# Selective-scan cross-attention followed by a top-6 routed mixture-of-experts feed-forward layer

A Trainium2 kernel in raw Bass, and a series of changes to it. Each change is traced through the code, then its result is given.

For each of 4 batches the kernel projects and convolves a context, runs a 16-state selective scan in 8 chunks of two states, gates and adds the residual, then routes tokens to 32 experts plus 2 shared ones over 47 weight tiles in 24 pairs. The helper `run` emits all steps of batch 0 first; its loop then interleaves the 24 FFN pairs of batch `i` with the steps of batch `i + 1`. The tensor engine multiplies into PSUM, the scalar engine evaluates exp, ln and relu, the vector engine does elementwise work and scans, gpsimd folds the chunk products, and the sync engine loads inputs and stores `ot`. Explicit semaphores order the work across engines: their counts scale with the batch, and the class `Steps` counts most same-engine dependencies.

## The inputs

The reference program's inputs, by name, type and shape:

~~~text
x: float32 [4, 256, 256]
ctx_1024: float32 [4, 256, 128]
L0_xattn_in_proj_w: float32 [256, 128]
L0_xattn_conv_w: float32 [256, 4]
L0_xattn_conv_b: float32 [256]
L0_xattn_x_proj_w: float32 [40, 256]
L0_xattn_dt_proj_w: float32 [256, 8]
L0_xattn_dt_proj_b: float32 [256]
L0_xattn_A_log: float32 [256, 16]
L0_xattn_D: float32 [256]
L0_ffn_sw1: float32 [2, 256, 176]
L0_ffn_sb1: float32 [2, 176]
L0_ffn_sw2: float32 [2, 176, 256]
L0_ffn_sb2: float32 [2, 256]
L0_ffn_rw1: float32 [32, 256, 176]
L0_ffn_rb1: float32 [32, 176]
L0_ffn_rw2: float32 [32, 176, 256]
L0_ffn_rb2: float32 [32, 256]
L0_ffn_router_w: float32 [256, 32]
L0_ffn_router_b: float32 [32]
~~~

## The kernel

This version passes the check below.

~~~python
from contextlib import ExitStack
import concourse.bass as bass
from concourse import mybir
F32 = mybir.dt.float32
BF16 = mybir.dt.bfloat16
ALU = mybir.AluOpType
ACT = mybir.ActivationFunctionType
AX = mybir.AxisListType
P = 128
B, L, DX = 4, 256, 256
DC_IN = 128
KD = DX // P
NS, DR, KC = 16, 8, 4
NR, NSH, HID, TOPK = 32, 2, 176, 6
NT_R = NR * HID // P
NT = -(-(NR + NSH) * HID // P)
NP = (NT + 1) // 2
NC = NS // 2
EPS = 1e-5
LOWEST = -3.0e38
HUGE = 3.0e38
WCH = 4
PAR = {}
_at = 0
for _name, _n in (("win", DX), ("xbc", KD * 3 * 2 * NS), ("xdt", KD * DR), ("cw", KD * KC), ("cb", KD), ("dtb", KD),
                  ("alog", KD * NS), ("dd", KD), ("rw", KD * NR), ("rb", NR), ("b1", NT), ("ident", P)):
    PAR[_name] = (_at, _at + _n)
    _at += _n
NPAR = _at
STEPS = [("xin", 0), ("conv", 0), ("u", 1), ("xdbl", 2), ("split", 2), ("dt", 3), ("delta", 3), ("zgate", 4)]
STEPS += [(("chunk", c), 4 + (c * 14) // 8) for c in range(NC)]
STEPS += [("x1", 18), ("mean", 19), ("centre", 19), ("var", 20), ("norm", 20), ("logits", 21), ("gates", 21),
          ("turn", 23)]
def xattn_ffn_kernel(nc: bass.Bass, xT_d, xr_d, ctx_d, par_d, small_d, wall_d, selg_d, selbc_d, out_d):
    ctx = ExitStack()
    with ctx:
        def sb(name, shape, dt=F32):
            return ctx.enter_context(nc.sbuf_tensor(name, shape, dt))
        def ps(name, shape, dt=F32):
            return ctx.enter_context(nc.psum_tensor(name, shape, dt))
        def sem(name):
            return ctx.enter_context(nc.semaphore(name))
        xT = sb("xT", [P, KD, B, L])
        xr = sb("xr", [P, KD, B, DX])
        ctxT = sb("ctxT", [P, B, L])
        par = sb("par", [P, NPAR])
        small = sb("small", [NR + NSH, 2 * DX])
        wall = sb("wall", [P, NT, 4 * P])
        selg = sb("selg", [3 * NR, NT_R, P], BF16)
        selbc = sb("selbc", [3 * 2 * NS, 2 * NS, P], BF16)
        def pv(name):
            return par[:, PAR[name][0]:PAR[name][1]]
        win, cb, dtb, dd, rb, b1, ident = (pv(n) for n in ("win", "cb", "dtb", "dd", "rb", "b1", "ident"))
        xbc = pv("xbc").rearrange("p (k m) -> p k m", k=KD)
        xdt = pv("xdt").rearrange("p (k m) -> p k m", k=KD)
        cw = pv("cw").rearrange("p (k m) -> p k m", k=KD)
        rw = pv("rw").rearrange("p (k m) -> p k m", k=KD)
        dtw = small[0:DR, 0:DX]
        b2x = small[:, DX:2 * DX]
        identb = sb("identb", [P, P], BF16)
        meanw = sb("meanw", [P, P])
        aneg = sb("aneg", [P, KD * NS])
        epsc = sb("epsc", [P, 1])
        st6 = sb("st6", [P, KD * B, 6])
        mv = sb("mv", [P, KD, B, 2])
        rs1 = sb("rs1", [P, KD, B, 1])
        t1 = sb("t1", [P, KD, B, 1])
        cv = sb("cv", [P, KD, L])
        e1 = sb("e1", [P, KD, L])
        rec = sb("rec", [P, KD, L])
        u = sb("u", [P, KD, L])
        bcx = sb("bcx", [96, L])
        bcr = sb("bcr", [96, L])
        bcm = sb("bcm", [96, L], BF16)
        bcs = sb("bcs", [96, L], BF16)
        dtl = sb("dtl", [DR, L])
        v, sp = rec, e1
        delta = sb("delta", [P, KD, L])
        du = sb("du", [P, KD, L])
        zz = cv
        sz = sb("sz", [P, KD, L])
        dA = sb("dA", [P, KD, 2 * L])
        bu = sb("bu", [P, KD, 2 * L])
        pr = sb("pr", [P, KD, 2 * L])
        ya = sb("ya", [P, KD, 2 * L])
        y = sb("y", [P, KD, L])
        x1 = sb("x1", [P, 2, KD, L])
        xc = sb("xc", [P, KD, L])
        sq = y
        r2 = sb("r2", [P, L])
        n1 = sb("n1", [P, L])
        n2 = sb("n2", [P, L])
        xs = sb("xs", [P, KD, L])
        xn = sb("xn", [P, 2, KD, L])
        lg = sb("lg", [P, 2, NR + 2])
        m8 = sb("m8", [P, 2, 8])
        nm = sb("nm", [P, 2])
        sink = sb("sink", [P, 1])
        rep = sb("rep", [P, 2, NR + 2])
        ex = sb("ex", [P, 2, NR])
        mask = sb("mask", [P, 2, NR])
        em = sb("em", [P, 2, NR])
        sm = sb("sm", [P, 2])
        rsm = sb("rsm", [P, 2])
        g34 = sb("g34", [P, 2, NR + NSH])
        gr = sb("gr", [P, 2, NR])
        g3 = sb("g3", [P, 2, 3, NR], BF16)
        gst = sb("gst", [3 * NR, 2, L], BF16)
        gT = sb("gT", [NR + NSH, L])
        r = sb("r", [P, 2, 2, L])
        hg = sb("hg", [P, 2, 2, L])
        ot = sb("ot", [P, KD, L])
        z = [ps(f"z{i}", [P, 2, L]) for i in range(2)]
        gb = [ps(f"gb{i}", [P, 2, L]) for i in range(2)]
        acc = ps("acc", [P, KD, L])
        bb = ps("bb", [P, 2, L])
        cc = ps("cc", [P, 2, L])
        misc = ps("misc", [P, 2, L])
        miscb = misc[:].rearrange("p a b -> p (a b)").bitcast(BF16)
        ld_ctx, ld_par, ld_xr, ld_xT, ld_sel, ld_selg = (sem(n) for n in
                                                         ("ld_ctx", "ld_par", "ld_xr", "ld_xT", "ld_sel", "ld_selg"))
        ld_w = [sem(f"ld_w{i}") for i in range(-(-NT // WCH))]
        dve_step, act_step, pool_step = sem("dve_step"), sem("act_step"), sem("pool_step")
        aexp_done, aneg_done, const_done = sem("aexp_done"), sem("aneg_done"), sem("const_done")
        var1_done, ln1_done, rstd1_done = sem("var1_done"), sem("ln1_done"), sem("rstd1_done")
        names = ["xin_done", "conv_done", "econv_done", "u_done", "xdbl_done", "dtl_done", "bcs_done", "dt_done",
                 "v_done", "sp_done", "delta_done", "zz_done", "ez_done", "b_ready", "c_ready", "bu_done", "da_ready",
                 "scan_done", "prod_done", "y_folded", "x1_done", "xs_done", "mean_done", "xc_done", "sq_done", "var_done", "r2_done",
                 "xn_done", "logits_done", "nm_done", "ex_done", "g3_done", "turned", "gates_done",
                 "z_ready", "relu_done", "hg_done", "acc_done", "ot_done", "stored", "bn_done"]
        S = {n: sem(n) for n in names}
        block = ctx.enter_context(nc.Block())
        class Steps:
            def __init__(self, eng, s):
                self.eng, self.s, self.n, self.per, self.base = eng, s, 0, 0, 0
            def start(self, b):
                if self.per == 0 and self.n:
                    self.per = self.n
                assert self.per == 0 or self.n == self.per
                self.n, self.base = 0, b * self.per
            def did(self, ins):
                ins.then_inc(self.s, 1)
                self.n += 1
            def wait(self):
                self.eng.wait_ge(self.s, self.base + self.n)
            def then(self, ins):
                self.did(ins)
                self.wait()
        def run(eng, ffn_pair, ffn_end, step):
            for name, _ in STEPS:
                step(name, 0)
            with eng.Fori(0, B - 1) as i:
                for p in range(NP):
                    if ffn_pair:
                        ffn_pair(i, p)
                    for name, at in STEPS:
                        if at == p:
                            step(name, i + 1)
                if ffn_end:
                    ffn_end(i)
            if ffn_pair:
                for p in range(NP):
                    ffn_pair(B - 1, p)
            if ffn_end:
                ffn_end(B - 1)
        @block.sync
        def _(eng):
            eng.dma_start(par[:], par_d).then_inc(ld_par, 16)
            eng.dma_start(ctxT[:], ctx_d).then_inc(ld_ctx, 16)
            eng.dma_start(small[:], small_d).then_inc(ld_par, 16)
            eng.dma_start(xr[:], xr_d).then_inc(ld_xr, 16)
            eng.dma_start(selbc[:], selbc_d).then_inc(ld_sel, 16)
            eng.dma_start(xT[:], xT_d).then_inc(ld_xT, 16)
            eng.dma_start(selg[:], selg_d).then_inc(ld_selg, 16)
            for i, s in enumerate(ld_w):
                a, e = i * WCH, min(NT, (i + 1) * WCH)
                eng.dma_start(wall[:, a:e, :], wall_d[:, a:e, :]).then_inc(s, 16)
            with eng.Fori(0, B) as i:
                eng.wait_ge(S["ot_done"], i + 1)
                eng.dma_start(out_d[:, :, i, :], ot[:]).then_inc(S["stored"], 16)
            eng.wait_ge(S["stored"], 16 * B)
        @block.tensor
        def _(pe):
            def step(name, b):
                if name == "xin":
                    if type(b) is int:
                        pe.wait_ge(ld_par, 32)
                        pe.wait_ge(ld_ctx, 16)
                    for k in range(KD):
                        mm = pe.matmul(misc[:, k, :], win[:, k * P:(k + 1) * P], ctxT[:, b, :], start=True, stop=True)
                    mm.then_inc(S["xin_done"], 1)
                elif name == "xdbl":
                    pe.wait_ge(S["u_done"], b + 1)
                    for k in range(KD):
                        pe.matmul(misc[0:96, 0, :], xbc[:, k, :], u[:, k, :], start=k == 0, stop=k == KD - 1)
                    for k in range(KD):
                        mm = pe.matmul(misc[0:DR, 1, :], xdt[:, k, :], u[:, k, :], start=k == 0, stop=k == KD - 1)
                    mm.then_inc(S["xdbl_done"], 1)
                elif name == "dt":
                    pe.wait_ge(S["dtl_done"], b + 1)
                    for k in range(KD):
                        mm = pe.matmul(misc[:, k, :], dtw[:, k * P:(k + 1) * P], dtl[:], start=True, stop=True)
                    mm.then_inc(S["dt_done"], 1)
                elif type(name) is tuple:
                    c = name[1]
                    if c == 0:
                        if type(b) is int:
                            pe.wait_ge(ld_sel, 16)
                        pe.wait_ge(S["bcs_done"], b + 1)
                    else:
                        pe.wait_ge(S["bu_done"], b * NC + c)
                    for j in range(2):
                        mm = pe.matmul(bb[:, j, :], selbc[:, 2 * c + j, :], bcs[:], start=True, stop=True)
                    mm.then_inc(S["b_ready"], 1)
                    if c:
                        pe.wait_ge(S["prod_done"], b * NC + c)
                    for j in range(2):
                        mm = pe.matmul(cc[:, j, :], selbc[:, NS + 2 * c + j, :], bcs[:], start=True, stop=True)
                    mm.then_inc(S["c_ready"], 1)
                elif name == "mean":
                    if type(b) is int:
                        pe.wait_ge(const_done, 3)
                    pe.wait_ge(S["x1_done"], b + 1)
                    for k in range(KD):
                        mm = pe.matmul(misc[:, 0, :], meanw[:], x1[:, b % 2, k, :], start=k == 0, stop=k == KD - 1)
                    mm.then_inc(S["mean_done"], 1)
                elif name == "var":
                    pe.wait_ge(S["sq_done"], b + 1)
                    for k in range(KD):
                        mm = pe.matmul(misc[:, 0, :], meanw[:], sq[:, k, :], start=k == 0, stop=k == KD - 1)
                    mm.then_inc(S["var_done"], 1)
                elif name == "logits":
                    pe.wait_ge(S["xs_done"], b + 1)
                    for t in range(2):
                        for k in range(KD):
                            mm = pe.matmul(misc[:, t, 0:NR], xs[:, k, t * P:(t + 1) * P], rw[:, k, :],
                                           start=k == 0, stop=k == KD - 1)
                    mm.then_inc(S["logits_done"], 1)
                elif name == "turn":
                    pe.wait_ge(S["g3_done"], b + 1)
                    for t in range(2):
                        pe.transpose(miscb[0:3 * NR, t * P:(t + 1) * P],
                                     g3[:, t].rearrange("p a b -> p (a b)"), identb[:])
                    for t in range(2):
                        mm = pe.transpose(misc[0:NR + NSH, 1, t * P:(t + 1) * P], g34[:, t, :], ident)
                    mm.then_inc(S["turned"], 1)
            def second_layer(b, p):
                pe.wait_ge(S["hg_done"], b * NP + p + 1)
                if p == 0:
                    pe.wait_ge(S["ot_done"], b)
                    for k in range(KD):
                        pe.matmul(acc[:, k, :], b2x[:, k * P:(k + 1) * P], gT[:], start=k == 0, stop=False,
                                  skip_group_check=True)
                for t in range(2 * p, min(2 * p + 2, NT)):
                    for k in range(KD):
                        mm = pe.matmul(acc[:, k, :], wall[:, t, (2 + k) * P:(3 + k) * P], hg[:, p % 2, t % 2, :],
                                       start=False, stop=t == NT - 1, skip_group_check=True)
                if p == NP - 1:
                    mm.then_inc(S["acc_done"], 1)
            def pair(b, p):
                if p == 0:
                    pe.wait_ge(S["gates_done"], b + 1)
                    pe.wait_ge(S["xn_done"], b + 1)
                    pe.wait_ge(ld_selg, 16)
                for t in range(2 * p, min(2 * p + 2, NT)):
                    if t % WCH == 0:
                        pe.wait_ge(ld_w[t // WCH], 16)
                    for k in range(KD):
                        mm = pe.matmul(z[p % 2][:, t % 2, :], wall[:, t, k * P:(k + 1) * P], xn[:, b % 2, k, :],
                                       start=k == 0, stop=k == KD - 1)
                    if t < NT_R:
                        mm = pe.matmul(gb[p % 2][:, t % 2, :], selg[:, t, :], gst[:, b % 2, :], start=True, stop=True)
                mm.then_inc(S["z_ready"], 1)
                if p:
                    second_layer(b, p - 1)
            run(pe, pair, lambda b: second_layer(b, NP - 1), step)
        @block.scalar
        def _(act):
            me = Steps(act, act_step)
            act.wait_ge(ld_par, 32)
            act.activation(aneg[:], pv("alog"), ACT.Exp).then_inc(aexp_done, 1)
            def step(name, b):
                if name == "xin":
                    me.start(b)
                    if type(b) is int:
                        act.wait_ge(var1_done, 1)
                        act.activation(t1[:], mv[:, :, :, 1:2], ACT.Ln, bias=epsc[:]).then_inc(ln1_done, 1)
                        act.wait_ge(ln1_done, 1)
                        act.activation(rs1[:], t1[:], ACT.Exp, scale=-0.5).then_inc(rstd1_done, 1)
                elif name == "conv":
                    act.wait_ge(S["conv_done"], b + 1)
                    act.activation(e1[:], cv[:], ACT.Exp, scale=-1.0).then_inc(S["econv_done"], 1)
                elif name == "delta":
                    act.wait_ge(S["v_done"], b + 1)
                    me.then(act.activation(sp[:], v[:], ACT.Abs))
                    me.then(act.activation(sp[:], sp[:], ACT.Exp, scale=-1.0))
                    act.activation(sp[:], sp[:], ACT.Ln, bias=1.0).then_inc(S["sp_done"], 1)
                elif name == "zgate":
                    act.wait_ge(S["zz_done"], b + 1)
                    act.activation(e1[:], zz[:], ACT.Exp, scale=-1.0).then_inc(S["ez_done"], 1)
                elif type(name) is tuple:
                    c = name[1]
                    if c == 0:
                        act.wait_ge(S["delta_done"], b + 1)
                        if type(b) is int:
                            act.wait_ge(aneg_done, 1)
                    for k in range(KD):
                        if c:
                            act.wait_ge(S["scan_done"], (b * NC + c - 1) * KD + k + 1)
                        for j in range(2):
                            n = k * NS + 2 * c + j
                            ins = act.activation(dA[:, k, j * L:(j + 1) * L], delta[:, k, :], ACT.Exp,
                                                 scale=aneg[:, n:n + 1])
                        ins.then_inc(S["da_ready"], 1)
                elif name == "centre":
                    act.wait_ge(S["xc_done"], b + 1)
                    act.activation(sq[:], xc[:], ACT.Square).then_inc(S["sq_done"], 1)
                elif name == "norm":
                    act.wait_ge(S["var_done"], b + 1)
                    me.then(act.activation(r2[:], misc[:, 0, :], ACT.Ln, bias=epsc[:]))
                    act.activation(r2[:], r2[:], ACT.Exp, scale=-0.5).then_inc(S["r2_done"], 1)
                elif name == "logits":
                    act.wait_ge(S["xs_done"], b + 1)
                    act.activation(xn[:, b % 2], xs[:], ACT.Copy).then_inc(S["xn_done"], 1)
                elif name == "gates":
                    act.wait_ge(S["nm_done"], b + 1)
                    for t in range(2):
                        ins = act.activation(ex[:, t, :], lg[:, t, 0:NR], ACT.Exp, bias=nm[:, t:t + 1])
                    ins.then_inc(S["ex_done"], 1)
                elif name == "turn":
                    act.wait_ge(S["turned"], b + 1)
                    act.activation(gst[:, b % 2, :], miscb[0:3 * NR, 0:L], ACT.Copy)
                    act.activation(gT[:], misc[0:NR + NSH, 1, :], ACT.Copy).then_inc(S["gates_done"], 1)
            def pair(b, p):
                act.wait_ge(S["z_ready"], b * NP + p + 1)
                for t in range(2 * p, min(2 * p + 2, NT)):
                    ins = act.activation(r[:, p % 2, t % 2, :], z[p % 2][:, t % 2, :], ACT.Relu, bias=b1[:, t:t + 1])
                ins.then_inc(S["relu_done"], 1)
            run(act, pair, None, step)
        @block.vector
        def _(dve):
            me = Steps(dve, dve_step)
            dve.memset(epsc[:], EPS).then_inc(const_done, 1)
            dve.memset(meanw[:], 1.0 / DX).then_inc(const_done, 1)
            dve.memset(lg[:], LOWEST)
            dve.memset(g34[:], 1.0 / NSH)
            dve.wait_ge(ld_par, 32)
            dve.tensor_copy(identb[:], ident).then_inc(const_done, 1)
            dve.wait_ge(aexp_done, 1)
            dve.tensor_scalar(aneg[:], aneg[:], -1.0, None, ALU.mult).then_inc(aneg_done, 1)
            def step(name, b):
                if name == "xin":
                    me.start(b)
                elif name == "conv":
                    dve.wait_ge(S["xin_done"], b + 1)
                    for k in range(KD):
                        me.did(dve.tensor_scalar(cv[:, k, :], misc[:, k, :], cw[:, k, KC - 1:KC], cb[:, k:k + 1],
                                                 ALU.mult, ALU.add))
                    for s in range(1, KC):
                        me.wait()
                        for k in range(KD):
                            ins = dve.scalar_tensor_tensor(cv[:, k, s:], misc[:, k, 0:L - s],
                                                           cw[:, k, KC - 1 - s:KC - s], cv[:, k, s:],
                                                           ALU.mult, ALU.add)
                            if s < KC - 1:
                                me.did(ins)
                    ins.then_inc(S["conv_done"], 1)
                    if type(b) is int:
                        dve.wait_ge(ld_xr, 16)
                        for n in range(KD * B):
                            ins = dve.bn_stats(st6[:, n, :], xr[:, n // B, n % B, :])
                        ins.then_inc(S["bn_done"], 1)
                        dve.wait_ge(S["bn_done"], 1)
                        for n in range(KD * B):
                            ins = dve.bn_aggr(mv[:, n // B, n % B, :], st6[:, n, :])
                        ins.then_inc(var1_done, 1)
                elif name == "u":
                    dve.wait_ge(S["econv_done"], b + 1)
                    me.then(dve.tensor_scalar(e1[:], e1[:], 1.0, None, ALU.add))
                    me.then(dve.reciprocal(rec[:], e1[:]))
                    dve.tensor_tensor(u[:], cv[:], rec[:], ALU.mult).then_inc(S["u_done"], 1)
                elif name == "split":
                    dve.wait_ge(S["xdbl_done"], b + 1)
                    me.did(dve.tensor_copy(bcx[:], misc[0:96, 0, :]))
                    dve.tensor_copy(dtl[:], misc[0:DR, 1, :]).then_inc(S["dtl_done"], 1)
                    me.wait()
                    me.then(dve.tensor_copy(bcs[:], bcx[:]))
                    me.then(dve.tensor_tensor(bcr[:], bcx[:], bcs[:], ALU.subtract))
                    me.then(dve.tensor_copy(bcm[:], bcr[:]))
                    dve.tensor_copy(bcs[32:64, :], bcm[32:64, :])
                    dve.tensor_tensor(bcs[64:96, :], bcr[64:96, :], bcm[64:96, :],
                                      ALU.subtract).then_inc(S["bcs_done"], 1)
                elif name == "delta":
                    dve.wait_ge(S["dt_done"], b + 1)
                    for k in range(KD):
                        ins = dve.tensor_scalar(v[:, k, :], misc[:, k, :], dtb[:, k:k + 1], None, ALU.add)
                    ins.then_inc(S["v_done"], 1)
                    dve.wait_ge(S["sp_done"], b + 1)
                    me.then(dve.scalar_tensor_tensor(delta[:], v[:], 0.0, sp[:], ALU.max, ALU.add))
                    dve.tensor_tensor(du[:], delta[:], u[:], ALU.mult).then_inc(S["delta_done"], 1)
                elif name == "zgate":
                    if type(b) is int:
                        dve.wait_ge(rstd1_done, 1)
                    for k in range(KD):
                        ins = dve.tensor_scalar(zz[:, k, :], xr[:, k, b, :], mv[:, k, b, 0:1], rs1[:, k, b, :],
                                                ALU.subtract, ALU.mult)
                    ins.then_inc(S["zz_done"], 1)
                    dve.wait_ge(S["ez_done"], b + 1)
                    me.then(dve.tensor_scalar(e1[:], e1[:], 1.0, None, ALU.add))
                    me.then(dve.reciprocal(rec[:], e1[:]))
                    me.did(dve.tensor_tensor(sz[:], zz[:], rec[:], ALU.mult))
                elif type(name) is tuple:
                    c = name[1]
                    g = b * NC + c
                    if c:
                        dve.wait_ge(S["prod_done"], g)
                    dve.wait_ge(S["b_ready"], g + 1)
                    for k in range(KD):
                        ins = dve.tensor_tensor(bu[:, k, :].rearrange("p (j l) -> p j l", j=2), bb[:],
                                                du[:, k:k + 1, :].broadcast_to([P, 2, L]), ALU.mult)
                    ins.then_inc(S["bu_done"], 1)
                    dve.wait_ge(S["bu_done"], g + 1)
                    for k in range(KD):
                        dve.wait_ge(S["da_ready"], g * KD + k + 1)
                        for j in range(2):
                            one = slice(j * L, (j + 1) * L)
                            ins = dve.tensor_tensor_scan(bu[:, k, one], dA[:, k, one], bu[:, k, one], 0.0, ALU.mult,
                                                         ALU.add)
                        ins.then_inc(S["scan_done"], 1)
                    dve.wait_ge(S["c_ready"], g + 1)
                    for k in range(KD):
                        dve.wait_ge(S["scan_done"], g * KD + k + 1)
                        if c > 1:
                            dve.wait_ge(S["y_folded"], (b * NC + c - 2) * KD + k + 1 )
                        dst = ya if c == 0 else pr
                        ins = dve.tensor_tensor(dst[:, k, :], bu[:, k, :], cc[:].rearrange("p a b -> p (a b)"), ALU.mult)
                    ins.then_inc(S["prod_done"], 1)
                elif name == "x1":
                    dve.wait_ge(S["y_folded"], (b + 1) * NC * KD)
                    if type(b) is int:
                        dve.wait_ge(ld_xT, 16)
                    for k in range(KD):
                        me.did(dve.scalar_tensor_tensor(y[:, k, :], u[:, k, :], dd[:, k:k + 1], y[:, k, :], ALU.mult,
                                                        ALU.add))
                    me.wait()
                    me.then(dve.tensor_tensor(y[:], y[:], sz[:], ALU.mult))
                    dve.tensor_tensor(x1[:, b % 2], y[:], xT[:, :, b, :], ALU.add).then_inc(S["x1_done"], 1)
                elif name == "centre":
                    dve.wait_ge(S["mean_done"], b + 1)
                    dve.tensor_tensor(xc[:], x1[:, b % 2], misc[:, 0:1, :].broadcast_to([P, KD, L]),
                                      ALU.subtract).then_inc(S["xc_done"], 1)
                elif name == "norm":
                    dve.wait_ge(S["r2_done"], b + 1)
                    me.then(dve.scalar_tensor_tensor(n1[:], misc[:, 0, :], EPS, r2[:], ALU.add, ALU.mult))
                    me.then(dve.tensor_tensor(n2[:], n1[:], r2[:], ALU.mult))
                    me.then(dve.tensor_scalar(n1[:], n2[:], -0.5, 1.5, ALU.mult, ALU.add))
                    me.then(dve.tensor_tensor(n2[:], n1[:], r2[:], ALU.mult))
                    dve.tensor_tensor(xs[:], xc[:], n2[:].rearrange("p (o l) -> p o l", o=1)
                                      .broadcast_to([P, KD, L]), ALU.mult).then_inc(S["xs_done"], 1)
                elif name == "gates":
                    dve.wait_ge(S["logits_done"], b + 1)
                    me.then(dve.tensor_tensor(lg[:, :, 0:NR], misc[:, :, 0:NR],
                                              rb.rearrange("p (o n) -> p o n", o=1).broadcast_to([P, 2, NR]), ALU.add))
                    dve.memset(sink[:], 0.0)
                    for t in range(2):
                        me.did(dve.max(m8[:, t, :], lg[:, t, 0:NR]))
                    me.wait()
                    dve.tensor_scalar(nm[:], m8[:, :, 0], -1.0, None, ALU.mult).then_inc(S["nm_done"], 1)
                    me.then(dve.memset(m8[:, :, TOPK:8], LOWEST))
                    dve.memset(sink[:], 0.0)
                    for t in range(2):
                        me.did(dve.match_replace(rep[:, t, :], m8[:, t, :], lg[:, t, :], HUGE))
                    me.wait()
                    me.then(dve.tensor_tensor(mask[:], rep[:, :, 0:NR], lg[:, :, 0:NR], ALU.not_equal))
                    dve.wait_ge(S["ex_done"], b + 1)
                    me.then(dve.tensor_tensor(em[:], ex[:], mask[:], ALU.mult))
                    me.then(dve.tensor_reduce(sm[:], em[:], AX.X, ALU.add))
                    me.then(dve.reciprocal(rsm[:], sm[:]))
                    for t in range(2):
                        me.did(dve.tensor_scalar(g34[:, t, 0:NR], em[:, t, :], rsm[:, t:t + 1], None, ALU.mult))
                    me.wait()
                    me.then(dve.tensor_copy(g3[:, :, 0, :], g34[:, :, 0:NR]))
                    me.then(dve.tensor_tensor(gr[:], g34[:, :, 0:NR], g3[:, :, 0, :], ALU.subtract))
                    me.then(dve.tensor_copy(g3[:, :, 1, :], gr[:]))
                    dve.tensor_tensor(g3[:, :, 2, :], gr[:], g3[:, :, 1, :], ALU.subtract).then_inc(S["g3_done"], 1)
            def pair(b, p):
                dve.wait_ge(S["relu_done"], b * NP + p + 1)
                if 2 * p < NT_R:
                    ins = dve.tensor_tensor(hg[:, p % 2], r[:, p % 2], gb[p % 2][:], ALU.mult)
                else:
                    n = min(2, NT - 2 * p)
                    ins = dve.tensor_scalar(hg[:, p % 2, 0:n], r[:, p % 2, 0:n], 1.0 / NSH, None, ALU.mult)
                ins.then_inc(S["hg_done"], 1)
            def end(b):
                dve.wait_ge(S["acc_done"], b + 1)
                if type(b) is int:
                    dve.wait_ge(S["stored"], 16 * b)
                else:
                    dve.wait_ge(S["stored"], b * 16)
                dve.tensor_tensor(ot[:], acc[:], x1[:, b % 2], ALU.add).then_inc(S["ot_done"], 1)
            run(dve, pair, end, step)
        @block.gpsimd
        def _(pool):
            def step(name, b):
                if type(name) is tuple:
                    c = name[1]
                    if c == 0:
                        return
                    pool.wait_ge(S["prod_done"], b * NC + c + 1)
                    for k in range(KD):
                        if c > 1 :
                            pool.wait_ge(S["y_folded"], (b * NC + c - 2) * KD + k + 1)
                        pool.tensor_tensor(ya[:, k, :], ya[:, k, :], pr[:, k, :], ALU.add).then_inc(S["y_folded"], 1)
                elif name == "x1":
                    for k in range(KD):
                        pool.wait_ge(S["y_folded"], (b * NC + NC - 2) * KD + k + 1)
                        pool.tensor_tensor(y[:, k, :], ya[:, k, 0:L], ya[:, k, L:2 * L], ALU.add).then_inc(S["y_folded"], 1)
            run(pool, None, None, step)
def kernel(**inputs):
    import ml_dtypes
    import numpy as np
    import concourse.bacc as bacc
    from concourse.bass_utils import run_bass_kernel_spmd
    def get(n):
        return np.asarray(inputs[n])
    def halves(a):
        return a.reshape((KD, P) + a.shape[1:]).swapaxes(0, 1)
    x = get("x")
    xa = {k: get("L0_xattn_" + k) for k in ("in_proj_w", "conv_w", "conv_b", "x_proj_w", "dt_proj_w", "dt_proj_b",
                                            "A_log", "D")}
    ff = {k: get("L0_ffn_" + k) for k in ("sw1", "sb1", "sw2", "sb2", "rw1", "rb1", "rw2", "rb2", "router_w",
                                          "router_b")}
    f32 = x.dtype
    nh = (NR + NSH) * HID
    w1 = np.zeros((DX, NT * P), f32)
    w1[:, :NR * HID] = ff["rw1"].transpose(1, 0, 2).reshape(DX, -1)
    w1[:, NR * HID:nh] = ff["sw1"].transpose(1, 0, 2).reshape(DX, -1)
    w2 = np.zeros((NT * P, DX), f32)
    w2[:NR * HID] = ff["rw2"].reshape(-1, DX)
    w2[NR * HID:nh] = ff["sw2"].reshape(-1, DX)
    b1 = np.zeros((NT * P,), f32)
    b1[:NR * HID] = ff["rb1"].reshape(-1)
    b1[NR * HID:nh] = ff["sb1"].reshape(-1)
    wall = np.concatenate([w1.reshape(KD, P, NT, P).transpose(1, 2, 0, 3).reshape(P, NT, KD * P),
                           w2.reshape(NT, P, DX).transpose(1, 0, 2)], axis=2)
    xp = halves(xa["x_proj_w"].T)
    par = np.zeros((P, NPAR), f32)
    def put(name, a):
        par[:, PAR[name][0]:PAR[name][1]] = a.reshape(P, -1)
    put("win", xa["in_proj_w"].T)
    put("xbc", np.concatenate([xp[:, :, DR:]] * 3, axis=2))
    put("xdt", xp[:, :, :DR])
    put("cw", halves(xa["conv_w"]))
    put("cb", halves(xa["conv_b"]))
    put("dtb", halves(xa["dt_proj_b"]))
    put("alog", halves(xa["A_log"]))
    put("dd", halves(xa["D"]))
    put("rw", halves(ff["router_w"]))
    put("rb", np.broadcast_to(ff["router_b"], (P, NR)))
    put("b1", b1.reshape(NT, P).T)
    put("ident", np.eye(P, dtype=f32))
    small = np.zeros((NR + NSH, 2 * DX), f32)
    small[:DR, :DX] = xa["dt_proj_w"].T
    small[:NR, DX:] = ff["rb2"]
    small[NR:, DX:] = ff["sb2"]
    expert = np.arange(NR * HID) // HID
    selg = np.tile((expert[None, :] == np.arange(NR)[:, None]), (3, 1)).astype(ml_dtypes.bfloat16)
    selbc = np.tile(np.eye(2 * NS), (3, 1)).astype(ml_dtypes.bfloat16)
    selbc = np.repeat(selbc[:, :, None], P, axis=2)
    arrays = {
        "in_xT": halves(x.transpose(2, 0, 1)),
        "in_xr": halves(x.transpose(1, 0, 2)),
        "in_ctx": get("ctx_1024").transpose(2, 0, 1),
        "in_par": par,
        "in_small": small,
        "in_wall": wall,
        "in_selg": selg.reshape(3 * NR, NT_R, P),
        "in_selbc": selbc,
    }
    arrays = {k: np.ascontiguousarray(a) for k, a in arrays.items()}
    nc = bacc.Bacc("TRN2", target_bir_lowering=False, num_devices=1)
    args = [nc.dram_tensor(k, a.shape, mybir.dt.from_np(a.dtype), kind="ExternalInput").ap() for k, a in arrays.items()]
    out = nc.dram_tensor("out_0", (P, KD, B, L), F32, kind="ExternalOutput").ap()
    xattn_ffn_kernel(nc, *args, out)
    r = run_bass_kernel_spmd(nc, [arrays], core_ids=[0])
    o = r.results[0]["out_0"]
    return np.ascontiguousarray(o.transpose(2, 3, 1, 0).reshape(B, L, DX))
~~~

## The check

Each version is built for the chip and then run in the instruction-level simulator with its race detector on. The run must end, and the outputs must be finite and agree with the reference within bounds. A version can fail by a data race (a PSUM bank conflict among them), a semaphore race, a deadlock, NaN or inf, wrong values, a read of memory that it has not written, or a refusal by the build. The simulator fills memory that was never written with NaN and refuses most reads of bytes that still belong to an earlier tile.

## Change 1, to the kernel above

~~~diff
--- before.py
+++ after.py
@@ -342,8 +342,8 @@
             me = Steps(dve, dve_step)
             dve.memset(epsc[:], EPS).then_inc(const_done, 1)
             dve.memset(meanw[:], 1.0 / DX).then_inc(const_done, 1)
-            dve.memset(lg[:], LOWEST)
-            dve.memset(g34[:], 1.0 / NSH)
+            dve.memset(lg[:], LOWEST).then_inc(S["ot_done"], 1)
+            dve.memset(g34[:], 1.0 / NSH).then_inc(S["stored"], 16)
             dve.wait_ge(ld_par, 32)
             dve.tensor_copy(identb[:], ident).then_inc(const_done, 1)
             dve.wait_ge(aexp_done, 1)
~~~

The change makes the startup memset of `lg` add 1 to `ot_done` and the startup memset of `g34` add 16 to `stored`, and leaves every wait on the two semaphores as it was. Two things are to be checked: whether the sync engine's wait for `i + 1` on `ot_done` passes only after `ot` holds batch `i`, and whether `end` overwrites `ot` only after the previous store has read it.

`dve.memset(lg[:], LOWEST).then_inc(S["ot_done"], 1)` is the third instruction of the vector engine and no wait stands before it, so `ot_done` is 1 at startup. The sync engine issues its loads without a wait and comes to `eng.wait_ge(S["ot_done"], i + 1)` with `i` = 0, which asks for 1. `ot` is written by the `tensor_tensor` in `end`, and `end(0)` stands behind `acc_done` >= 1, after eight scan chunks and 24 FFN pairs. The wait passes on the memset alone, and the store of batch 0 reads `ot` before it has been written.

The memset of `g34` adds 16 to `stored`. `end(1)` waits for `b * 16` = 16, which the memset already supplies, so that count no longer shows that store 0 has read `ot`. In `second_layer`, `pe.wait_ge(S["ot_done"], b)` is loosened for `acc` in the same way. Both loosened waits first ask for a count above 0 in batch 1, while the store of the unwritten `ot` is issued at startup, so the read of unwritten memory is met first.

Verdict: it reads memory that it has not written, or goes out of bounds.

Result: the version read memory that it had not written, or went out of bounds.

~~~text
RuntimeError: Attempt to read data for sbuf tensor ot (id: 63) accessed memory that's uninitialized
~~~

## Change 2, to the kernel above

~~~diff
--- before.py
+++ after.py
@@ -176,9 +176,9 @@
                 a, e = i * WCH, min(NT, (i + 1) * WCH)
                 eng.dma_start(wall[:, a:e, :], wall_d[:, a:e, :]).then_inc(s, 16)
             with eng.Fori(0, B) as i:
-                eng.wait_ge(S["ot_done"], i + 1)
+                eng.wait_ge(S["ot_done"], i + 2)
                 eng.dma_start(out_d[:, :, i, :], ot[:]).then_inc(S["stored"], 16)
-            eng.wait_ge(S["stored"], 16 * B)
+            eng.wait_ge(S["stored"], 16 * (B + 1))
         @block.tensor
         def _(pe):
             def step(name, b):
@@ -247,7 +247,7 @@
             def second_layer(b, p):
                 pe.wait_ge(S["hg_done"], b * NP + p + 1)
                 if p == 0:
-                    pe.wait_ge(S["ot_done"], b)
+                    pe.wait_ge(S["ot_done"], b + 1)
                     for k in range(KD):
                         pe.matmul(acc[:, k, :], b2x[:, k * P:(k + 1) * P], gT[:], start=k == 0, stop=False,
                                   skip_group_check=True)
@@ -277,6 +277,7 @@
         @block.scalar
         def _(act):
             me = Steps(act, act_step)
+            act.preload_act_table_set("natural_log_exp_and_others")
             act.wait_ge(ld_par, 32)
             act.activation(aneg[:], pv("alog"), ACT.Exp).then_inc(aexp_done, 1)
             def step(name, b):
@@ -342,8 +343,8 @@
             me = Steps(dve, dve_step)
             dve.memset(epsc[:], EPS).then_inc(const_done, 1)
             dve.memset(meanw[:], 1.0 / DX).then_inc(const_done, 1)
-            dve.memset(lg[:], LOWEST)
-            dve.memset(g34[:], 1.0 / NSH)
+            dve.memset(lg[:], LOWEST).then_inc(S["ot_done"], 1)
+            dve.memset(g34[:], 1.0 / NSH).then_inc(S["stored"], 16)
             dve.wait_ge(ld_par, 32)
             dve.tensor_copy(identb[:], ident).then_inc(const_done, 1)
             dve.wait_ge(aexp_done, 1)
@@ -493,10 +494,7 @@
                 ins.then_inc(S["hg_done"], 1)
             def end(b):
                 dve.wait_ge(S["acc_done"], b + 1)
-                if type(b) is int:
-                    dve.wait_ge(S["stored"], 16 * b)
-                else:
-                    dve.wait_ge(S["stored"], b * 16)
+                dve.wait_ge(S["stored"], b * 16 + 16)
                 dve.tensor_tensor(ot[:], acc[:], x1[:, b % 2], ALU.add).then_inc(S["ot_done"], 1)
             run(dve, pair, end, step)
         @block.gpsimd
~~~

The change adds startup increments to `ot_done` and `stored`, raises the thresholds of the waits on them, merges the two branches in `end`, and preloads a named activation table set. Two things are to be checked: whether each raised wait in sync, `second_layer` and `end` still stands for the same event as before, and whether `stored` may be raised by both a memset and the output DMAs.

`ot_done` gains 1 from the memset of `lg` and 1 from each `end`, so `end(b)` brings it to `b` + 2. The sync wait for `i + 2` needs `end(i)`. `second_layer` with `b + 1` needs `end(b - 1)`, which read `acc`; for batch 0 the memset suffices, and no wait stands before it. In `end`, `b * 16 + 16` is the memset's 16 plus `b` stores.

`end(0)` waits for 16, which only the memset can give, before it releases store 0, and `end(b)` waits for store `b - 1` before it releases store `b`. One source is in flight at a time and each threshold equals all that has been issued; the last is 16 * 5 = 80. The Trainium skill, "DMA: Bandwidth & Descriptors", asks for a semaphore that is 0 at first DMA use; `stored` holds 16, yet what each wait proves rests on this sum.

The preloaded set holds exp and ln by the Trainium skill, "ScalarE: Activation LUTs", and a compiler pass loads whatever else an activation needs.

Verdict: it passes the check.

Result: the version passed the check.

## Change 3, to the kernel above

~~~diff
--- before.py
+++ after.py
@@ -95,7 +95,6 @@
         lg = sb("lg", [P, 2, NR + 2])
         m8 = sb("m8", [P, 2, 8])
         nm = sb("nm", [P, 2])
-        sink = sb("sink", [P, 1])
         rep = sb("rep", [P, 2, NR + 2])
         ex = sb("ex", [P, 2, NR])
         mask = sb("mask", [P, 2, NR])
@@ -461,13 +460,13 @@
                     dve.wait_ge(S["logits_done"], b + 1)
                     me.then(dve.tensor_tensor(lg[:, :, 0:NR], misc[:, :, 0:NR],
                                               rb.rearrange("p (o n) -> p o n", o=1).broadcast_to([P, 2, NR]), ALU.add))
-                    dve.memset(sink[:], 0.0)
+                    dve.nop()
                     for t in range(2):
                         me.did(dve.max(m8[:, t, :], lg[:, t, 0:NR]))
                     me.wait()
                     dve.tensor_scalar(nm[:], m8[:, :, 0], -1.0, None, ALU.mult).then_inc(S["nm_done"], 1)
                     me.then(dve.memset(m8[:, :, TOPK:8], LOWEST))
-                    dve.memset(sink[:], 0.0)
+                    dve.nop()
                     for t in range(2):
                         me.did(dve.match_replace(rep[:, t, :], m8[:, t, :], lg[:, t, :], HUGE))
                     me.wait()
~~~

The change removes the `sink` buffer and puts `dve.nop()` where its two memsets stood in the `gates` step. Two things are to be checked: whether the sum written to `lg` has completed before `dve.max` reads it, and whether the memset of `m8[:, :, TOPK:8]` has completed before `match_replace` reads `m8`.

The sum into `lg` is issued through `me.then`, which adds 1 to `dve_step` and then waits for `self.base + self.n`. Earlier steps of a batch count 23 increments, so the sum is number 24 of 38, and the wait asks for 38 * `b` + 24. That is every increment issued so far on this engine's own counter, so it passes only when the sum has completed. The memset of `sink` carried no `then_inc` and was not in the count; `dve.max` stood behind the wait and still does.

The two `dve.max` are numbers 25 and 26, and `me.wait()` follows them before `nm` reads `m8[:, :, 0]`. The memset of `m8[:, :, TOPK:8]` is number 27, again through `me.then`, so the wait for 38 * `b` + 27 passes before `dve.nop()` and `match_replace` are issued. All eight columns of `m8` are complete by then: six from `dve.max`, two from the memset. The increments per batch stay 38, so the assertion in `start` and every base `b * self.per` hold.

Verdict: it passes the check.

Result: the version passed the check.

## Change 4, to the kernel above

~~~diff
--- before.py
+++ after.py
@@ -247,7 +247,7 @@
             def second_layer(b, p):
                 pe.wait_ge(S["hg_done"], b * NP + p + 1)
                 if p == 0:
-                    pe.wait_ge(S["ot_done"], b)
+                    pe.wait_ge(S["ot_done"], b + 1)
                     for k in range(KD):
                         pe.matmul(acc[:, k, :], b2x[:, k * P:(k + 1) * P], gT[:], start=k == 0, stop=False,
                                   skip_group_check=True)
~~~

The change raises by one the `ot_done` count that `second_layer` waits for before the first matmul of a batch into `acc`. Two things are to be checked: whether `ot_done` can reach `b + 1` before the matmuls of batch `b` into `acc` have run, and whether `end` has read the previous batch's `acc` before the matmul with `start=k == 0` overwrites it.

`ot_done` gains 1 in each `end`, and `end(b)` first waits for `acc_done` >= `b + 1`. That count comes from the last matmul of `second_layer(b, NP - 1)`, in the same batch. `second_layer(0, 0)`, called from `pair(0, 1)`, now waits for `ot_done` >= 1 before its first matmul into `acc`. The tensor engine thus waits for `end(0)`, and `end(0)` waits for `second_layer(0, 23)`, which lies further along the tensor engine's own stream.

The other engines run dry behind it. `pair(0, 0)` and `pair(0, 1)` raise `z_ready` to 2 before the blocked wait, so `relu_done` also reaches 2. The scalar engine then stops in `pair(0, 2)` at `z_ready` >= 3 and the vector engine at `relu_done` >= 3, 22 pairs short of `end(0)`. `ot_done` stays 0 and the circle is closed.

For the second place, batch 1 with a count of 1 already meant that `end(0)` had read `acc`. The raised count is never tested there, because batch 0 does not get past its first matmul into `acc`: a deadlock.

Verdict: it deadlocks.

Result: the version deadlocked.

~~~text
DeadlockException: Deadlock detected!
simulate(): machine quiescent with 49 timeline(s) still parked — deadlock:
  core 0 I-1008: parked on SemWait { wait: SyncWait { sync_type: semaphore, id: 161, ant_name: Some("z_ready"), wait_mode: sem_ge_reg, wait_value: None, wait_reg: Some("Activation_tmp_1005") }, receive_overhead_ns: 8 }
  core 0 I-1009: parked on DeviceAcquire { device: Engine { engine: Activation, component: WAIT_STAGE }, role: OTHER, parts: DeviceParts { mask: 65535, mode: 0 } }
  core 0 I-1011: parked on DeviceAcquire { device: Engine { engine: Activation, component: WAIT_STAGE }, role: OTHER, parts: DeviceParts { mask: 65535, mode: 0 } }
[cut]
~~~

## Change 5, to the kernel above

~~~diff
--- before.py
+++ after.py
@@ -176,9 +176,9 @@
                 a, e = i * WCH, min(NT, (i + 1) * WCH)
                 eng.dma_start(wall[:, a:e, :], wall_d[:, a:e, :]).then_inc(s, 16)
             with eng.Fori(0, B) as i:
-                eng.wait_ge(S["ot_done"], i + 1)
+                eng.wait_ge(S["ot_done"], i + 2)
                 eng.dma_start(out_d[:, :, i, :], ot[:]).then_inc(S["stored"], 16)
-            eng.wait_ge(S["stored"], 16 * B)
+            eng.wait_ge(S["stored"], 16 * (B + 1))
         @block.tensor
         def _(pe):
             def step(name, b):
~~~

The change raises by one the `ot_done` count that the sync engine waits for before each store, and raises its final wait on `stored` by 16. Two things are to be checked: whether `ot_done` can reach `i + 2` for every `i` while `end` itself waits on `stored`, and whether the increments of `stored` add up to `16 * (B + 1)`.

`end(0)` brings `ot_done` to 1 and `end(1)` brings it to 2. With `i` = 0 the sync engine now waits for `i + 2` = 2, so store 0 stands behind `end(1)`. `end(1)` runs in the loop and, after its wait on `acc_done` and before it writes `ot`, executes `dve.wait_ge(S["stored"], b * 16)`, which asks for 16. Those 16 come from store 0.

The order of events closes the circle. `end(0)` waits for 0 on `stored`, writes `ot` and raises `ot_done` to 1. `second_layer(1, 0)` asks for 1 and goes on, and `acc_done` reaches 2. The vector engine enters `end(1)` with `stored` at 0 and stops, while the sync engine stops at `ot_done` 1 of 2. The tensor engine later stops too: `second_layer(2, 0)` needs `hg_done` at 49, and two batches of 24 pairs gave 48.

At the second place, four stores add 64 and the final wait asks for `16 * (B + 1)` = 80; also `i` = 3 asks for 5 where four calls of `end` give 4. The sync engine never leaves `i` = 0, so the first circle is the deadlock.

Verdict: it deadlocks.

Result: the version deadlocked.

~~~text
DeadlockException: Deadlock detected!
simulate(): machine quiescent with 8 timeline(s) still parked — deadlock:
  Core 0: DVE waits for SP, SP waits for DVE.
  The program has branches, so an instruction said to be still to come may never run.
  Core 0: DVE is stuck at I-2387 (FusedRegOps, just before kernel.py:500): stored (Sem166) is 0 and must be >= 16. SP I-83 (DMACopy, kernel.py:180) would add 16, but comes 1 instruction after I-2349, where SP is stuck.
  Core 0: SP is stuck at I-2349 (FusedRegOps, just before kernel.py:180): ot_done (Sem165) is 1 and must be >= 2. DVE I-2125 (TensorTensor, kernel.py:500) adds 1 on each pass of its loop, and DVE is stuck in that loop at I-2387; 1 more instruction would add to it.
[cut]
~~~
